# A change to a kernel

A Trainium2 kernel in Tile for eight cores. Each change is traced through the code before it is run; then its result is given, and at the end why.

## The reference

~~~python
import numpy as np
import jax
import jax.numpy as jnp
def _softmax(x, axis=-1):
    return jax.nn.softmax(x, axis=axis)
def _gelu(x):
    return jax.nn.gelu(x, approximate=True)
def _silu(x):
    return jax.nn.silu(x)
def _sigmoid(x):
    return jax.nn.sigmoid(x)
def _layernorm(x, axis=-1, eps=1e-5):
    m = jnp.mean(x, axis=axis, keepdims=True)
    v = jnp.var(x, axis=axis, keepdims=True)
    return (x - m) / jnp.sqrt(v + eps)
def _scatter_add(tgt, idx, src, axis=0):
    return tgt.at[idx].add(src)
def _segment_sum(src, seg, n):
    return jax.ops.segment_sum(src, seg, n)
kernel_name = 'mk_adj_preln_d2_adj_512_3f3451'
def setup_float32(seed: int = 0):
    np.random.seed(seed)
    _w = jnp.asarray
    def _rec_inputs():
        import jax
        import jax.numpy as jnp
        _gk = jax.random.key(0)
        x = -0.0002928 + 1 * jax.random.normal(jax.random.fold_in(_gk, 1), (32, 512, 512), jnp.float32)
        _a = jax.random.bernoulli(jax.random.fold_in(_gk, 2), 0.0078125, (512, 512))
        _af = _a.astype(jnp.float32)
        adj = _af
        return x, adj
    x, adj = _rec_inputs()
    def _L0_gnn_setup():
        import jax, jax.numpy as jnp
        import numpy as np
        B, N, D, H = (4, 2048, 512, 8)
        HD = D // H
        key = jax.random.key(0)
        ks = jax.random.split(key, 10)
        x = jax.random.normal(ks[0], (B, N, D), dtype=jnp.float32)
        adj = (jax.random.uniform(ks[1], (N, N)) < 0.1).astype(jnp.float32)
        s = 1.0 / np.sqrt(D)
        Wq = jax.random.normal(ks[2], (D, D), dtype=jnp.float32) * s
        Wk = jax.random.normal(ks[3], (D, D), dtype=jnp.float32) * s
        Wv = jax.random.normal(ks[4], (D, D), dtype=jnp.float32) * s
        Wo = jax.random.normal(ks[5], (D, D), dtype=jnp.float32) * s
        bq = jnp.zeros((D,), jnp.float32)
        bk = jnp.zeros((D,), jnp.float32)
        bv = jnp.zeros((D,), jnp.float32)
        bo = jnp.zeros((D,), jnp.float32)
        return {'x': x, 'adj': adj, 'Wq': Wq, 'bq': bq, 'Wk': Wk, 'bk': bk, 'Wv': Wv, 'bv': bv, 'Wo': Wo, 'bo': bo}
    _L0_gnn_all = _L0_gnn_setup()
    _L0_gnn_in = {k: v for k, v in _L0_gnn_all.items() if k in ('Wq', 'bq', 'Wk', 'bk', 'Wv', 'bv', 'Wo', 'bo', )}
    del _L0_gnn_all
    def _L1_gnn_setup():
        import jax, jax.numpy as jnp
        import numpy as np
        ALPHA = 0.2
        key = jax.random.key(0)
        k0, k1, k2, k3 = jax.random.split(key, 4)
        B, N, C, F = (64, 1024, 512, 512)
        x = jax.random.normal(k0, (B, N, C), dtype=jnp.float32)
        W = jax.random.normal(k1, (C, F), dtype=jnp.float32) * (1.414 / np.sqrt(C + F))
        a = jax.random.normal(k2, (2 * F, 1), dtype=jnp.float32) * (1.414 / np.sqrt(2 * F + 1))
        beta = jnp.ones((1,), dtype=jnp.float32)
        mask = (jax.random.uniform(k3, (N, N)) < 0.3).astype(jnp.float32)
        return {'x': x, 'W': W, 'a': a, 'beta': beta, 'mask': mask}
    _L1_gnn_all = _L1_gnn_setup()
    _L1_gnn_in = {k: v for k, v in _L1_gnn_all.items() if k in ('W', 'a', 'beta', )}
    del _L1_gnn_all
    return {
        "x": x,
        "adj": adj,
        "L0_gnn_Wq": _L0_gnn_in["Wq"],
        "L0_gnn_bq": _L0_gnn_in["bq"],
        "L0_gnn_Wk": _L0_gnn_in["Wk"],
        "L0_gnn_bk": _L0_gnn_in["bk"],
        "L0_gnn_Wv": _L0_gnn_in["Wv"],
        "L0_gnn_bv": _L0_gnn_in["bv"],
        "L0_gnn_Wo": _L0_gnn_in["Wo"],
        "L0_gnn_bo": _L0_gnn_in["bo"],
        "L1_gnn_W": _L1_gnn_in["W"],
        "L1_gnn_a": _L1_gnn_in["a"],
        "L1_gnn_beta": _L1_gnn_in["beta"],
    }
def reference_float32(x, adj, L0_gnn_Wq, L0_gnn_bq, L0_gnn_Wk, L0_gnn_bk, L0_gnn_Wv, L0_gnn_bv, L0_gnn_Wo, L0_gnn_bo, L1_gnn_W, L1_gnn_a, L1_gnn_beta):
    import jax
    import jax.numpy as jnp
    def _L0_gnn_ref(x, adj, Wq, bq, Wk, bk, Wv, bv, Wo, bo):
        import jax, jax.numpy as jnp
        import numpy as np
        B, N, D, H = (4, 2048, 512, 8)
        HD = D // H
        b, n, d = x.shape
        q = (x @ Wq + bq).reshape(b, n, H, HD)
        k = (x @ Wk + bk).reshape(b, n, H, HD)
        v = (x @ Wv + bv).reshape(b, n, H, HD)
        scores = jnp.einsum('bqhd,bkhd->bhqk', q, k) / jnp.sqrt(jnp.float32(HD))
        scores = scores + (1.0 - adj)[None, None, :, :] * -1000000000.0
        attn = jax.nn.softmax(scores, axis=-1)
        out = jnp.einsum('bhqk,bkhd->bqhd', attn, v).reshape(b, n, d)
        return out @ Wo + bo
    def _L1_gnn_ref(x, W, a, beta, mask):
        import jax, jax.numpy as jnp
        import numpy as np
        ALPHA = 0.2
        F_ = W.shape[1]
        h = jnp.einsum('bnc,cf->bnf', x, W)
        a1, a2 = (a[:F_, 0], a[F_:, 0])
        s1 = jnp.einsum('bnf,f->bn', h, a1)
        s2 = jnp.einsum('bnf,f->bn', h, a2)
        e = jax.nn.leaky_relu(s1[:, :, None] + s2[:, None, :], negative_slope=ALPHA)
        e = e * mask[None, :, :]
        att = jax.nn.softmax(e, axis=2)
        h_prime = jnp.einsum('bij,bjf->bif', att, h)
        return jax.nn.elu(h_prime + beta * h)
    h = jnp.maximum(_layernorm(x, axis=-1), 0.0)
    x = x + _L0_gnn_ref(h, adj, L0_gnn_Wq, L0_gnn_bq, L0_gnn_Wk, L0_gnn_bk, L0_gnn_Wv, L0_gnn_bv, L0_gnn_Wo, L0_gnn_bo)
    h = jnp.maximum(_layernorm(x, axis=-1), 0.0)
    x = x + _L1_gnn_ref(h, L1_gnn_W, L1_gnn_a, L1_gnn_beta, adj)
    return x
def setup_inputs():
    return {k: jnp.asarray(v).astype(jnp.bfloat16) for k, v in setup_float32(0).items()}
def reference(**inputs):
    out = reference_float32(**{k: v.astype(jnp.float32) for k, v in inputs.items()})
    return jax.tree.map(lambda v: v.astype(jnp.bfloat16), out)
~~~

## The kernel

This version passes the check below.

~~~python
import concourse.bass as bass
import concourse.tile as tile
from concourse import mybir
from concourse.replica_groups import get_cc_xor_peer_info
F32 = mybir.dt.float32
BF = mybir.dt.bfloat16
ACT = mybir.ActivationFunctionType
ALU = mybir.AluOpType
PSUM = bass.MemoryType.PSUM
B, N, D, H, HD = 4, 512, 512, 8, 64
T = 4
def input_shard_spec():
    return {"x": (("core_a", "core_b", "hbm"), None, None)}
def kernel(tc, ins, outs):
    nc = tc.nc
    out = outs[0]
    x_d = ins["x"]
    with (
        tc.tile_pool(name="const", bufs=1) as cst,
        tc.tile_pool(name="work", bufs=2) as wk,
        tc.tile_pool(name="small", bufs=4) as sm,
        tc.tile_pool(name="gath", bufs=1, space=bass.MemoryType.DRAM) as gp,
        tc.tile_pool(name="ps", bufs=2, space=PSUM) as ps,
    ):
        def mm_ps(shape=(128, 512), dt=F32, name="mm"):
            return ps.tile(list(shape), dt, tag="mm", bufs=4, name=name)
        xs = []
        for b in range(B):
            xt = cst.tile([128, T, D], BF, name=f"x{b}")
            xs.append(xt)
        for t in range(0, T, 2):
            nc.sync.dma_start(out=xs[0][:, t : t + 2, :], in_=x_d[0].rearrange("(p t) d -> p t d", t=T)[:, t : t + 2, :])
        def wload(key, eng):
            w = cst.tile([128, T, D], BF, name="w_" + key)
            eng.dma_start(out=w[:], in_=ins[key].rearrange("(t p) d -> p t d", p=128))
            return w
        wv = wload("L0_gnn_Wv", nc.scalar)
        adj = wk.tile([128, T, N], BF, tag="E", name="adj")
        nc.scalar.dma_start(out=adj[:], in_=ins["adj"].rearrange("(p t) k -> p t k", t=T))
        wq = wload("L0_gnn_Wq", nc.sync)
        wk_ = wload("L0_gnn_Wk", nc.sync)
        cols = cst.tile([128, 3, T], BF, name="cols")
        for i, key in enumerate(("L0_gnn_bq", "L0_gnn_bk", "L0_gnn_bv")):
            nc.sync.dma_start(out=cols[:, i, :], in_=ins[key].rearrange("(t p) -> p t", p=128))
        nc.sync.dma_start(out=xs[1][:], in_=x_d[1].rearrange("(p t) d -> p t d", t=T))
        wo = wload("L0_gnn_Wo", nc.sync)
        w1 = wload("L1_gnn_W", nc.sync)
        nc.sync.dma_start(out=xs[2][:], in_=x_d[2].rearrange("(p t) d -> p t d", t=T))
        nc.sync.dma_start(out=xs[3][:], in_=x_d[3].rearrange("(p t) d -> p t d", t=T))
        bo_b = cst.tile([128, D], BF, name="bo_b")
        nc.sync.dma_start(out=bo_b[:], in_=ins["L0_gnn_bo"][:].unsqueeze(0).to_broadcast([128, D]))
        acol = cst.tile([128, 2, T], BF, name="acol")
        nc.sync.dma_start(out=acol[:], in_=ins["L1_gnn_a"].rearrange("(k t p) one -> p k (t one)", k=2, p=128))
        beta_b = cst.tile([128, 1], BF, name="beta_b")
        nc.sync.dma_start(out=beta_b[:], in_=ins["L1_gnn_beta"][:].unsqueeze(0).to_broadcast([128, 1]))
        ident = cst.tile([128, 128], BF, name="ident")
        nc.gpsimd.memset(ident[:], 1.0)
        nc.gpsimd.affine_select(
            out=ident[:], in_=ident[:], pattern=[[-1, 128]], compare_op=ALU.is_equal, fill=0.0, base=0, channel_multiplier=1
        )
        ones = cst.tile([128, 128], BF, name="ones")
        nc.vector.memset(ones[:], 1.0)
        nc.scalar.preload_act_table_set("natural_log_exp_and_others")
        eps = cst.tile([128, 1], F32, name="eps")
        nc.vector.memset(eps[:], 1e-5)
        colsf = cst.tile([128, 3, T], F32, name="colsf")
        betaf = cst.tile([128, 1], F32, name="betaf")
        Rall = cst.tile([128, B, H + 1, T], F32, name="Rall")
        adjT = cst.tile([128, T, N], BF, name="adjT")
        maskT = cst.tile([128, T, N], BF, name="maskT")
        ne8 = cst.tile([128, N], BF, name="ne8")
        emp = cst.tile([128, N], BF, name="emp")
        def prep_adj():
            nc.vector.tensor_copy(colsf[:], cols[:])
            nc.vector.tensor_copy(betaf[:], beta_b[:])
            for tk in range(T):
                p = mm_ps((128, T, 128), BF)
                for tq in range(T):
                    nc.tensor.transpose(p[:, tq, :], adj[:, tq, tk::T], ident[:])
                nc.vector.tensor_copy(adjT[:, tk, :], p[:].rearrange("p a b -> p (a b)"))
            dg = mm_ps()
            for tk in range(T):
                nc.tensor.matmul(dg[:], ones[:], adjT[:, tk, :], start=tk == 0, stop=tk == T - 1)
            nc.vector.tensor_scalar(ne8[:], dg[:], 0.5, 0.125, ALU.is_ge, ALU.mult)
            nc.vector.tensor_scalar(emp[:], dg[:], 0.5, None, ALU.is_lt)
            for tk in range(T):
                nc.vector.tensor_tensor(maskT[:, tk, :], adjT[:, tk, :], emp[:], ALU.max)
        bo2 = cst.tile([128, D], F32, name="bo2")
        wa = cst.tile([128, T, 2], BF, name="wa")
        wa1b = cst.tile([128, T, 128], BF, name="wa1b")
        def prep_late():
            bvb = cst.tile([128, T, 128], BF, name="bvb")
            for t in range(T):
                nc.vector.tensor_copy(bvb[:, t, :], cols[:, 2, t : t + 1].to_broadcast([128, 128]))
            p = mm_ps()
            for t in range(T):
                nc.tensor.matmul(p[:], bvb[:, t, :], wo[:, t, :], start=t == 0, stop=t == T - 1)
            nc.vector.tensor_tensor(bo2[:], p[:], bo_b[:], ALU.add)
            w1T = wk.tile([128, T, D], BF, tag="E2", bufs=1, name="w1T")
            for ft in range(T):
                p = mm_ps((128, T, 128), BF)
                for ct in range(T):
                    nc.tensor.transpose(p[:, ct, :], w1[:, ct, ft * 128 : (ft + 1) * 128], ident[:])
                nc.scalar.activation(w1T[:, ft, :], p[:].rearrange("p a b -> p (a b)"), ACT.Copy)
            p = mm_ps((128, T, 2))
            for ct in range(T):
                for ft in range(T):
                    nc.tensor.matmul(
                        p[:, ct, :], w1T[:, ft, ct * 128 : (ct + 1) * 128], acol[:, :, ft], start=ft == 0, stop=ft == T - 1
                    )
            nc.vector.tensor_copy(wa[:], p[:])
            for t in range(T):
                nc.vector.tensor_copy(wa1b[:, t, :], wa[:, t, 0:1].to_broadcast([128, 128]))
            for t in range(T):
                nc.gpsimd.tensor_tensor(xs[0][:, t, :], xs[0][:, t, :], bo2[:], ALU.add)
            yield
        ov = out.rearrange("(r b) (p t) d -> b p r t d", b=B, t=T)
        nsend = [0]
        def send(b, t0, w, y):
            sem = cc.sems[nsend[0]]
            nsend[0] += 1
            last = b == B - 1
            for arm in tc.SwitchCoreId([mybir.EngineType.Pool, mybir.EngineType.SP]):
                lr = arm.logical
                r = lr % 8
                base = lr - r
                nd = arm.node_id_4
                if last:
                    region = G3[:, t0 // w]
                else:
                    region = G[b][t0 // w]
                if r:
                    pi = get_cc_xor_peer_info(lr, r, node_id_4=nd)
                    dst = region[:, r - 1, :] if last else region[r - 1]
                    cc.remote_dma(
                        dst,
                        y[:, t0 : t0 + w, :].rearrange("p t d -> p (t d)"),
                        remote_sem=sem,
                        pid=pi.peer_pid,
                        routing_id=pi.peer_routing_id,
                        dma_engine_mask=pi.peer_dma_mask,
                    )
                else:
                    cc.wait_entry_barrier(synchronizes=[region])
                    tot = sum(
                        get_cc_xor_peer_info(base + k, k, node_id_4=nd).peer_dma_mask.bit_count() for k in range(1, 8)
                    )
                    nc.sync.dma_start(out=ov[b, :, 0, t0 : t0 + w, :], in_=y[:, t0 : t0 + w, :])
                    cc.wait_inc(sem, tot, acquire=[region])
                    if last:
                        nc.sync.dma_start(
                            out=ov[b, :, 1:8, t0 : t0 + w, :], in_=region.rearrange("p r (t d) -> p r t d", t=w)
                        )
                    else:
                        for k in range(7):
                            nc.sync.dma_start(
                                out=ov[b, :, k + 1, t0 : t0 + w, :],
                                in_=region[k].rearrange("p (t d) -> p t d", t=w),
                            )
        def ln_parts(n=T):
            st = sm.tile([128, T, 6], F32, tag="st", name="st")
            mv = sm.tile([128, T, 2], F32, tag="mv", name="mv")
            ve = sm.tile([128, T], F32, tag="ve", name="ve")
            rs = sm.tile([128, T], F32, tag="rs", name="rs")
            def stats(src, t):
                nc.vector.bn_stats(st[:, t, :], src[:, t, :])
                nc.vector.bn_aggr(mv[:, t, :], st[:, t, :])
            def rstd(sl):
                nc.scalar.activation(ve[:, sl], mv[:, sl, 1], ACT.Ln, bias=eps[:])
                nc.scalar.activation(rs[:, sl], ve[:, sl], ACT.Exp, scale=-0.5)
            def norm(src, dst, t):
                nc.vector.tensor_scalar(
                    dst[:, t, :], src[:, t, :], mv[:, t, 0:1], rs[:, t : t + 1], ALU.subtract, ALU.mult
                )
            return stats, rstd, norm
        def layernorm(src, dst):
            stats, rstd, norm = ln_parts()
            for t in range(T):
                stats(src, t)
            rstd(slice(0, T))
            for t in range(T):
                norm(src, dst, t)
        def layernorm_fine(src, dst, dstT):
            stats, rstd, norm = ln_parts()
            for t in range(T):
                stats(src, t)
                rstd(slice(t, t + 1))
                norm(src, dst, t)
                transpose_token(dst, dstT, t, True)
        def transpose_block(src, dst, dt, relu):
            p = mm_ps((128, T, 128), BF)
            for t in range(T):
                nc.tensor.transpose(p[:, t, :], src[:, t, dt * 128 : (dt + 1) * 128], ident[:])
            f = ACT.Relu if relu else ACT.Copy
            nc.scalar.activation(dst[:, dt, :], p[:].rearrange("p a b -> p (a b)"), f)
        def transpose_token(src, dst, t, relu):
            p = mm_ps((128, T, 128), BF)
            for dt in range(T):
                nc.tensor.transpose(p[:, dt, :], src[:, t, dt * 128 : (dt + 1) * 128], ident[:])
            f = ACT.Relu if relu else ACT.Copy
            nc.scalar.activation(dst[:, :, t * 128 : (t + 1) * 128], p[:], f)
        def project(out_ps, lhs, rhs):
            for dt in range(T):
                nc.tensor.matmul(out_ps, lhs(dt), rhs(dt), start=dt == 0, stop=dt == T - 1)
        st_a = {}
        st_o = {}
        def stage_a(b):
            hn = wk.tile([128, T, D], BF, tag="hn", bufs=1, name="hn")
            hT = wk.tile([128, T, N], BF, tag="hT", bufs=1, name="hT")
            if b == 0:
                layernorm_fine(xs[b], hn, hT)
            else:
                layernorm(xs[b], hn)
                yield
                for dt in range(T):
                    transpose_block(hn, hT, dt, True)
            yield
            QT = wk.tile([128, T, N], BF, tag="QT", name="QT")
            KT = wk.tile([128, T, N], BF, tag="KT", name="KT")
            V = wk.tile([128, T, H, HD + 1], BF, tag="V", name="V")
            st_a[b] = (QT, KT, V)
            nc.gpsimd.memset(V[:, :, :, HD : HD + 1], 1.0)
            def qk(m):
                sl = slice(m * 128, (m + 1) * 128)
                p = mm_ps()
                project(p[:], lambda dt: wq[:, dt, sl], lambda dt: hT[:, dt, :])
                nc.vector.scalar_tensor_tensor(QT[:, m, :], p[:], colsf[:, 0, m : m + 1], ne8[:], ALU.add, ALU.mult)
                p = mm_ps()
                project(p[:], lambda dt: wk_[:, dt, sl], lambda dt: hT[:, dt, :])
                nc.scalar.activation(KT[:, m, :], p[:], ACT.Identity, bias=colsf[:, 1, m : m + 1])
            def vproj(t):
                sl = slice(t * 128, (t + 1) * 128)
                p = mm_ps()
                project(p[:], lambda dt: hT[:, dt, sl], lambda dt: wv[:, dt, :])
                nc.scalar.activation(V[:, t, :, 0:HD], p[:].rearrange("p (h d) -> p h d", h=H), ACT.Copy)
            if b == 0:
                for t in range(T):
                    vproj(t)
                prep_adj()
                for m in range(T):
                    qk(m)
                return
            qk(0)
            yield
            for t in range(T):
                vproj(t)
                yield
            for m in range(1, T):
                qk(m)
                yield
            for t in range(T):
                nc.gpsimd.tensor_tensor(xs[b][:, t, :], xs[b][:, t, :], bo2[:], ALU.add)
        def stage_b(b):
            QT, KT, V = st_a[b]
            O = wk.tile([128, T, D], BF, tag="O", name="O")
            st_o[b] = O
            def scores(m):
                P = wk.tile([128, 2, T, N], BF, tag="P", bufs=3, name="P")
                for kt in range(T):
                    s = ps.tile([128, 2, N], F32, tag="s", bufs=2, name="s")
                    for a in range(2):
                        sl = slice(a * 64, a * 64 + 64)
                        nc.tensor.matmul(
                            s[:, a, :], KT[sl, m, kt * 128 : (kt + 1) * 128], QT[sl, m, :], start=True, stop=True
                        )
                    nc.scalar.activation(P[:, :, kt, :], s[:], ACT.Exp)
                eng = (nc.vector, nc.gpsimd if m % 2 == 0 else nc.vector)
                for a in range(2):
                    eng[a].tensor_tensor(P[:, a], P[:, a], maskT[:], ALU.mult)
                return P
            def av(m, a, P):
                h = 2 * m + a
                o = mm_ps((128, T, HD + 1))
                for qt in range(T):
                    for kt in range(T):
                        nc.tensor.matmul(
                            o[:, qt, :],
                            P[:, a, kt, qt * 128 : (qt + 1) * 128],
                            V[:, kt, h, :],
                            start=kt == 0,
                            stop=kt == T - 1,
                        )
                nc.vector.reciprocal(Rall[:, b, h, :], o[:, :, HD])
                nc.vector.tensor_tensor(
                    O[:, :, h * HD : (h + 1) * HD],
                    o[:, :, 0:HD],
                    Rall[:, b, h, :].unsqueeze(2).to_broadcast([128, T, HD]),
                    ALU.mult,
                )
            P = {0: scores(0)}
            yield
            P[1] = scores(1)
            yield
            av(0, 0, P[0])
            yield
            P[2] = scores(2)
            yield
            av(1, 0, P[1])
            av(0, 1, P[0])
            yield
            av(1, 1, P[1])
            P[3] = scores(3)
            yield
            av(2, 0, P[2])
            yield
            av(3, 0, P[3])
            yield
            av(2, 1, P[2])
            av(3, 1, P[3])
            yield
        def stage_c(b):
            O = st_o[b]
            OT = wk.tile([128, T, N], BF, tag="OT", bufs=1, name="OT")
            for dt in range(T):
                transpose_block(O, OT, dt, False)
            yield
            x2 = xs[b]
            last = b == B - 1
            for t in range(T):
                p = mm_ps()
                project(p[:], lambda dt: OT[:, dt, t * 128 : (t + 1) * 128], lambda dt: wo[:, dt, :])
                nc.vector.tensor_tensor(x2[:, t, :], p[:], x2[:, t, :], ALU.add)
            yield
            hx = wk.tile([128, T, D], BF, tag="hx", bufs=1, name="hx")
            hxT = wk.tile([128, T, N], BF, tag="hxT", bufs=1, name="hxT")
            if last:
                layernorm_fine(x2, hx, hxT)
            else:
                layernorm(x2, hx)
                yield
                for dt in range(T):
                    transpose_block(hx, hxT, dt, True)
            yield
            s2p = mm_ps((128, T, 2))
            for t in range(T):
                project(s2p[:, t, :], lambda dt: hxT[:, dt, t * 128 : (t + 1) * 128], lambda dt: wa[:, dt, :])
            s2 = sm.tile([128, T, 2], F32, tag="s2", name="s2")
            nc.vector.tensor_copy(s2[:], s2p[:])
            s1p = mm_ps()
            project(s1p[:], lambda dt: wa1b[:, dt, :], lambda dt: hxT[:, dt, :])
            E = wk.tile([128, T, N], BF, tag="E", name="E")
            E2 = wk.tile([128, T, N], BF, tag="E2", bufs=1, name="E2")
            for t in range(T):
                nc.vector.scalar_tensor_tensor(E[:, t, :], s1p[:], s2[:, t, 1:2], adjT[:, t, :], ALU.add, ALU.mult)
                if last:
                    nc.vector.tensor_scalar(E2[:, t, :], E[:, t, :], 0.2, None, ALU.mult)
                    nc.vector.tensor_tensor(E[:, t, :], E[:, t, :], E2[:, t, :], ALU.max)
                    nc.scalar.activation(E[:, t, :], E[:, t, :], ACT.Exp)
            if not last:
                nc.vector.tensor_scalar(E2[:], E[:], 0.2, None, ALU.mult)
                nc.vector.tensor_tensor(E[:], E[:], E2[:], ALU.max)
                nc.scalar.activation(E[:], E[:], ACT.Exp)
            yield
            hh = wk.tile([128, T, D], BF, tag="hh", bufs=1, name="hh")
            for t in range(T):
                p = mm_ps()
                project(p[:], lambda dt: hxT[:, dt, t * 128 : (t + 1) * 128], lambda dt: w1[:, dt, :])
                nc.scalar.activation(hh[:, t, :], p[:], ACT.Copy)
                if t == 1:
                    yield
            bh = wk.tile([128, T, D], BF, tag="bh", bufs=1, name="bh")
            nc.gpsimd.tensor_scalar(bh[:], hh[:], betaf[:], 0.0, ALU.mult, ALU.add)
            yield
            rp = mm_ps((128, T, 1))
            for it in range(T):
                project(rp[:, it, :], lambda jt: E[:, jt, it * 128 : (it + 1) * 128], lambda jt: ones[:, 0:1])
            nc.vector.reciprocal(Rall[:, b, H, :], rp[:, :, 0])
            y = wk.tile([128, T, D], BF, tag="y", name="y")
            ex = wk.tile([128, T, D], BF, tag="ex", bufs=1, name="ex")
            for it in range(T):
                p = mm_ps()
                project(p[:], lambda jt: E[:, jt, it * 128 : (it + 1) * 128], lambda jt: hh[:, jt, :])
                nc.vector.scalar_tensor_tensor(
                    y[:, it, :], p[:], Rall[:, b, H, it : it + 1], bh[:, it, :], ALU.mult, ALU.add
                )
                nc.scalar.activation(ex[:, it, :], y[:, it, :], ACT.Exp)
                nc.vector.tensor_scalar(ex[:, it, :], ex[:, it, :], 1.0, -1.0, ALU.min, ALU.add)
                nc.vector.tensor_tensor(y[:, it, :], y[:, it, :], ex[:, it, :], ALU.max)
                (nc.gpsimd if b < B - 1 else nc.vector).tensor_tensor(y[:, it, :], y[:, it, :], x2[:, it, :], ALU.add)
                if b == B - 1:
                    send(b, it, 1, y)
                elif it % 2 == 1:
                    yield
            if b < B - 1:
                st_y[b] = y
        st_y = {}
        def interleave(main, nmain, fill, nfill):
            done = 0
            k = 0
            for _ in main:
                k += 1
                while done < nfill and done * nmain < k * nfill:
                    if next(fill, None) is StopIteration:
                        break
                    done += 1
            for _ in fill:
                pass
        def alternate(*gens):
            gens = list(gens)
            while gens:
                for g in list(gens):
                    try:
                        next(g)
                        yield
                    except StopIteration:
                        gens.remove(g)
        G = [[gp.tile([7, 128, 2 * D], BF, name=f"G{b}_{c}") for c in range(2)] for b in range(B - 1)]
        G3 = cst.tile([128, T, 7, D], BF, name="G3")
        with tc.collective(
            replica_groups=[list(range(8))],
            shared_outs=[G3[:]] + [g[:] for gb in G for g in gb],
            sems=2 * (B - 1) + T,
        ) as cc:
            for _ in stage_a(0):
                pass
            for b in range(B):
                fills = []
                if b:
                    fills.append(stage_c(b - 1))
                if b + 1 < B:
                    fills.append(stage_a(b + 1))
                if b == 0:
                    fills.append(prep_late())
                nf = 9 * (b > 0) + 10 * (b + 1 < B)
                interleave(stage_b(b), 9, alternate(*fills), nf)
                if b:
                    for c in range(2):
                        send(b - 1, 2 * c, 2, st_y[b - 1])
            for _ in stage_c(B - 1):
                pass
~~~

## The check

Each version is built for the chip and then run in the instruction-level simulator with its race detector on. The run must end, and the outputs must be finite and agree with the reference within bounds. A version can fail by a data race, a semaphore race, a deadlock, NaN or inf, wrong values, a read of memory that it has not written, or a refusal by the build. The simulator fills memory that was never written with NaN and refuses most reads of bytes that still belong to an earlier tile. Tile gives a tile its slot at its first write; tiles of one tag take their slots in the order in which the code first writes them, while other ready work may be reordered; a deadlock over slots is found when the kernel is built.

## Change 1, to the kernel above

~~~diff
--- before.py
+++ after.py
@@ -8,6 +8,8 @@
 ALU = mybir.AluOpType
 PSUM = bass.MemoryType.PSUM
 B, N, D, H, HD = 4, 512, 512, 8, 64
+MM, TR = 1.05, 0.27
+POOL_HEADS = ()
 T = 4
 def input_shard_spec():
     return {"x": (("core_a", "core_b", "hbm"), None, None)}
@@ -96,6 +98,7 @@
             for t in range(T):
                 nc.tensor.matmul(p[:], bvb[:, t, :], wo[:, t, :], start=t == 0, stop=t == T - 1)
             nc.vector.tensor_tensor(bo2[:], p[:], bo_b[:], ALU.add)
+            yield MM
             w1T = wk.tile([128, T, D], BF, tag="E2", bufs=1, name="w1T")
             for ft in range(T):
                 p = mm_ps((128, T, 128), BF)
@@ -209,73 +212,89 @@
             hT = wk.tile([128, T, N], BF, tag="hT", bufs=1, name="hT")
             if b == 0:
                 layernorm_fine(xs[b], hn, hT)
+                yield 4 * TR
             else:
                 layernorm(xs[b], hn)
-                yield
+                yield 0
                 for dt in range(T):
                     transpose_block(hn, hT, dt, True)
-            yield
+                    yield TR
             QT = wk.tile([128, T, N], BF, tag="QT", name="QT")
             KT = wk.tile([128, T, N], BF, tag="KT", name="KT")
             V = wk.tile([128, T, H, HD + 1], BF, tag="V", name="V")
             st_a[b] = (QT, KT, V)
             nc.gpsimd.memset(V[:, :, :, HD : HD + 1], 1.0)
-            def qk(m):
+            def q_unit(m):
                 sl = slice(m * 128, (m + 1) * 128)
                 p = mm_ps()
                 project(p[:], lambda dt: wq[:, dt, sl], lambda dt: hT[:, dt, :])
                 nc.vector.scalar_tensor_tensor(QT[:, m, :], p[:], colsf[:, 0, m : m + 1], ne8[:], ALU.add, ALU.mult)
+            def k_unit(m):
+                sl = slice(m * 128, (m + 1) * 128)
                 p = mm_ps()
                 project(p[:], lambda dt: wk_[:, dt, sl], lambda dt: hT[:, dt, :])
                 nc.scalar.activation(KT[:, m, :], p[:], ACT.Identity, bias=colsf[:, 1, m : m + 1])
-            def vproj(t):
+            def v_unit(t):
                 sl = slice(t * 128, (t + 1) * 128)
                 p = mm_ps()
                 project(p[:], lambda dt: hT[:, dt, sl], lambda dt: wv[:, dt, :])
                 nc.scalar.activation(V[:, t, :, 0:HD], p[:].rearrange("p (h d) -> p h d", h=H), ACT.Copy)
             if b == 0:
                 for t in range(T):
-                    vproj(t)
+                    v_unit(t)
+                yield 4 * MM
                 prep_adj()
-                for m in range(T):
-                    qk(m)
-                return
-            qk(0)
-            yield
-            for t in range(T):
-                vproj(t)
-                yield
-            for m in range(1, T):
-                qk(m)
-                yield
-            for t in range(T):
-                nc.gpsimd.tensor_tensor(xs[b][:, t, :], xs[b][:, t, :], bo2[:], ALU.add)
+                for m in range(2):
+                    q_unit(m)
+                    k_unit(m)
+                yield 4 * MM
+            else:
+                q_unit(0)
+                yield MM
+                k_unit(0)
+                yield MM
+                for t in range(T):
+                    v_unit(t)
+                    yield MM
+                q_unit(1)
+                yield MM
+                k_unit(1)
+                for t in range(T):
+                    nc.gpsimd.tensor_tensor(xs[b][:, t, :], xs[b][:, t, :], bo2[:], ALU.add)
+                yield MM
+            for m in (2, 3):
+                q_unit(m)
+                yield MM
+                k_unit(m)
+                yield MM
         def stage_b(b):
             QT, KT, V = st_a[b]
             O = wk.tile([128, T, D], BF, tag="O", name="O")
             st_o[b] = O
-            def scores(m):
-                P = wk.tile([128, 2, T, N], BF, tag="P", bufs=3, name="P")
-                for kt in range(T):
-                    s = ps.tile([128, 2, N], F32, tag="s", bufs=2, name="s")
+            P = {}
+            def score(i):
+                m, kt = divmod(i, T)
+                if kt == 0:
+                    P[m] = wk.tile([128, 2, T, N], BF, tag="P", bufs=3, name="P")
+                s = ps.tile([128, 2, N], F32, tag="s", bufs=2, name="s")
+                for a in range(2):
+                    sl = slice(a * 64, a * 64 + 64)
+                    nc.tensor.matmul(
+                        s[:, a, :], KT[sl, m, kt * 128 : (kt + 1) * 128], QT[sl, m, :], start=True, stop=True
+                    )
+                nc.scalar.activation(P[m][:, :, kt, :], s[:], ACT.Exp)
+                if kt == T - 1:
                     for a in range(2):
-                        sl = slice(a * 64, a * 64 + 64)
-                        nc.tensor.matmul(
-                            s[:, a, :], KT[sl, m, kt * 128 : (kt + 1) * 128], QT[sl, m, :], start=True, stop=True
-                        )
-                    nc.scalar.activation(P[:, :, kt, :], s[:], ACT.Exp)
-                eng = (nc.vector, nc.gpsimd if m % 2 == 0 else nc.vector)
-                for a in range(2):
-                    eng[a].tensor_tensor(P[:, a], P[:, a], maskT[:], ALU.mult)
-                return P
-            def av(m, a, P):
-                h = 2 * m + a
+                        eng = nc.gpsimd if (m, a) in POOL_HEADS else nc.vector
+                        eng.tensor_tensor(P[m][:, a], P[m][:, a], maskT[:], ALU.mult)
+            def av(h):
+                m, a = divmod(h, 2)
                 o = mm_ps((128, T, HD + 1))
                 for qt in range(T):
                     for kt in range(T):
                         nc.tensor.matmul(
                             o[:, qt, :],
-                            P[:, a, kt, qt * 128 : (qt + 1) * 128],
+                            P[m][:, a, kt, qt * 128 : (qt + 1) * 128],
                             V[:, kt, h, :],
                             start=kt == 0,
                             stop=kt == T - 1,
@@ -287,50 +306,31 @@
                     Rall[:, b, h, :].unsqueeze(2).to_broadcast([128, T, HD]),
                     ALU.mult,
                 )
-            P = {0: scores(0)}
-            yield
-            P[1] = scores(1)
-            yield
-            av(0, 0, P[0])
-            yield
-            P[2] = scores(2)
-            yield
-            av(1, 0, P[1])
-            av(0, 1, P[0])
-            yield
-            av(1, 1, P[1])
-            P[3] = scores(3)
-            yield
-            av(2, 0, P[2])
-            yield
-            av(3, 0, P[3])
-            yield
-            av(2, 1, P[2])
-            av(3, 1, P[3])
-            yield
+            return score, av
         def stage_c(b):
+            last = b == B - 1
             O = st_o[b]
             OT = wk.tile([128, T, N], BF, tag="OT", bufs=1, name="OT")
             for dt in range(T):
                 transpose_block(O, OT, dt, False)
-            yield
+                yield TR
             x2 = xs[b]
-            last = b == B - 1
             for t in range(T):
                 p = mm_ps()
                 project(p[:], lambda dt: OT[:, dt, t * 128 : (t + 1) * 128], lambda dt: wo[:, dt, :])
                 nc.vector.tensor_tensor(x2[:, t, :], p[:], x2[:, t, :], ALU.add)
-            yield
+                yield MM
             hx = wk.tile([128, T, D], BF, tag="hx", bufs=1, name="hx")
             hxT = wk.tile([128, T, N], BF, tag="hxT", bufs=1, name="hxT")
             if last:
                 layernorm_fine(x2, hx, hxT)
+                yield 4 * TR
             else:
                 layernorm(x2, hx)
-                yield
+                yield 0
                 for dt in range(T):
                     transpose_block(hx, hxT, dt, True)
-            yield
+                    yield TR
             s2p = mm_ps((128, T, 2))
             for t in range(T):
                 project(s2p[:, t, :], lambda dt: hxT[:, dt, t * 128 : (t + 1) * 128], lambda dt: wa[:, dt, :])
@@ -350,22 +350,21 @@
                 nc.vector.tensor_scalar(E2[:], E[:], 0.2, None, ALU.mult)
                 nc.vector.tensor_tensor(E[:], E[:], E2[:], ALU.max)
                 nc.scalar.activation(E[:], E[:], ACT.Exp)
-            yield
+            yield MM
             hh = wk.tile([128, T, D], BF, tag="hh", bufs=1, name="hh")
+            bh = wk.tile([128, T, D], BF, tag="bh", bufs=1, name="bh")
             for t in range(T):
                 p = mm_ps()
                 project(p[:], lambda dt: hxT[:, dt, t * 128 : (t + 1) * 128], lambda dt: w1[:, dt, :])
                 nc.scalar.activation(hh[:, t, :], p[:], ACT.Copy)
-                if t == 1:
-                    yield
-            bh = wk.tile([128, T, D], BF, tag="bh", bufs=1, name="bh")
-            nc.gpsimd.tensor_scalar(bh[:], hh[:], betaf[:], 0.0, ALU.mult, ALU.add)
-            yield
+                nc.gpsimd.tensor_scalar(bh[:, t, :], hh[:, t, :], betaf[:], 0.0, ALU.mult, ALU.add)
+                yield MM
             rp = mm_ps((128, T, 1))
             for it in range(T):
                 project(rp[:, it, :], lambda jt: E[:, jt, it * 128 : (it + 1) * 128], lambda jt: ones[:, 0:1])
             nc.vector.reciprocal(Rall[:, b, H, :], rp[:, :, 0])
             y = wk.tile([128, T, D], BF, tag="y", name="y")
+            st_y[b] = y
             ex = wk.tile([128, T, D], BF, tag="ex", bufs=1, name="ex")
             for it in range(T):
                 p = mm_ps()
@@ -376,55 +375,73 @@
                 nc.scalar.activation(ex[:, it, :], y[:, it, :], ACT.Exp)
                 nc.vector.tensor_scalar(ex[:, it, :], ex[:, it, :], 1.0, -1.0, ALU.min, ALU.add)
                 nc.vector.tensor_tensor(y[:, it, :], y[:, it, :], ex[:, it, :], ALU.max)
-                (nc.gpsimd if b < B - 1 else nc.vector).tensor_tensor(y[:, it, :], y[:, it, :], x2[:, it, :], ALU.add)
-                if b == B - 1:
+                (nc.vector if last else nc.gpsimd).tensor_tensor(y[:, it, :], y[:, it, :], x2[:, it, :], ALU.add)
+                if last:
                     send(b, it, 1, y)
-                elif it % 2 == 1:
-                    yield
-            if b < B - 1:
-                st_y[b] = y
+                yield MM
         st_y = {}
-        def interleave(main, nmain, fill, nfill):
-            done = 0
-            k = 0
-            for _ in main:
-                k += 1
-                while done < nfill and done * nmain < k * nfill:
-                    if next(fill, None) is StopIteration:
-                        break
-                    done += 1
-            for _ in fill:
-                pass
-        def alternate(*gens):
-            gens = list(gens)
-            while gens:
-                for g in list(gens):
-                    try:
-                        next(g)
-                        yield
-                    except StopIteration:
-                        gens.remove(g)
+        def pull(gen, n):
+            for _ in range(n):
+                w = next(gen, None)
+                if w is None:
+                    return
+                yield w
+        def chain(*parts):
+            for g, n in parts:
+                yield from pull(g, n)
+        ALL = 99
         G = [[gp.tile([7, 128, 2 * D], BF, name=f"G{b}_{c}") for c in range(2)] for b in range(B - 1)]
         G3 = cst.tile([128, T, 7, D], BF, name="G3")
-        with tc.collective(
+        with tc.manual_schedule(engines={mybir.EngineType.PE}), tc.collective(
             replica_groups=[list(range(8))],
             shared_outs=[G3[:]] + [g[:] for gb in G for g in gb],
             sems=2 * (B - 1) + T,
         ) as cc:
-            for _ in stage_a(0):
+            gA = {b: stage_a(b) for b in range(B)}
+            gC = {}
+            for _ in pull(gA[0], 3):
                 pass
+            spill = None
             for b in range(B):
-                fills = []
+                score, av = stage_b(b)
+                parts = [(gA[b], 4)]
+                total = 4 * MM
+                nxt = gA.get(b + 1)
                 if b:
-                    fills.append(stage_c(b - 1))
-                if b + 1 < B:
-                    fills.append(stage_a(b + 1))
-                if b == 0:
-                    fills.append(prep_late())
-                nf = 9 * (b > 0) + 10 * (b + 1 < B)
-                interleave(stage_b(b), 9, alternate(*fills), nf)
+                    c = gC[b - 1] = stage_c(b - 1)
+                    total += 8 * TR + 13 * MM
+                if nxt:
+                    total += 4 * TR + 8 * MM
+                if b and nxt:
+                    parts += [(nxt, 5), (c, 8), (nxt, 2), (c, 5), (nxt, 1), (c, 5), (nxt, 2), (c, 4), (nxt, 3)]
+                elif nxt:
+                    late = prep_late()
+                    total += 2 * MM
+                    parts += [(nxt, 7), (late, 1), (nxt, 3), (late, ALL), (nxt, 3)]
+                else:
+                    parts += [(c, ALL)]
+                fill = chain(*parts)
+                done = 0.0
+                for i in range(16):
+                    score(i)
+                    if 1 <= i < 3 and spill:
+                        spill(5 + i)
+                    if i >= 2:
+                        m, r = divmod(i - 2, 4)
+                        if i >= 6 and r < 2:
+                            av(2 * (m - 1) + r)
+                    while done < total * (i + 1) / 16:
+                        w = next(fill, None)
+                        if w is None:
+                            break
+                        done += w
+                for _ in fill:
+                    pass
+                spill = av
                 if b:
-                    for c in range(2):
-                        send(b - 1, 2 * c, 2, st_y[b - 1])
+                    for c2 in range(2):
+                        send(b - 1, 2 * c2, 2, st_y[b - 1])
+            for h in (6, 7):
+                spill(h)
             for _ in stage_c(B - 1):
                 pass
~~~

### Trace

1. The diff, hunk by hunk.
   - Constants `MM`, `TR` and an empty `POOL_HEADS`.
   - `prep_late` gets `yield MM` after the `bo2` write.
   - `stage_a` is cut into q, k and v units with weighted yields. Tags touched: hn, hT, QT, KT, V and PSUM tag mm.
   - `stage_b` becomes `score(i)` and `av(h)` over a dict `P`. Tags: P (bufs 3), s (bufs 2), mm, O.
   - `stage_c` gets finer yields, `bh` is written per t, and `st_y[b]` is set early.
   - The driver becomes `pull`, `chain`, `manual_schedule` on PE and `spill`. Send semaphores are untouched.

2. Generator counts.
   - `stage_a(0)` yields `4 * TR`, `4 * MM`, `4 * MM`, which are the 3 of `pull(gA[0], 3)`. Then q2, k2, q3, k3 make 4.
   - `stage_a(b>0)` yields 0, four TR, q0, k0, four v, q1, k1: 13, then 4.
   - The nxt pulls are 7+3+3 = 13 at b=0, and 5+2+1+2+3 = 13 at b=1,2.
   - `stage_c` yields 4 + 4 + 1 + 4 + 1 + 4 + 4 = 22, and the parts take 8+5+5+4 = 22.
   - No statement follows a last yield in either generator, so nothing is left unemitted.

3. Does a zero or bare yield end a generator early? `yield 0` gives w = 0, which is not None, so it passes both tests. The last `yield` of `prep_late` gives None and `pull` returns. By then the `wa`, `wa1b` and `xs[0]` lines have been emitted, so only an empty tail is dropped.

4. Are QT and KT written before `score` reads them? `score(0..7)` needs m=0,1, finished in the 3 or 13 units of the iteration before. `score(8)` needs m=2. At b=0 the total is 4.2+1.08+8.4+2.1 = 15.78, so the target after i=7 is 7.89, beyond the 4.2 of the four gA units. At b=1 the total is 29.49, 1.843 a step, so the four units are out by i=1. At b=3 the total is 20.01, 1.25 a step, and they are out by i=2. Every m=2 and m=3 unit comes first.

5. P slots, three of them, with PE held in code order. A `score` two trips after a P's first Exp needs that Exp done, since s has two buffers. So the old P must be free by then.
   - `av(0)`, `av(1)` come at i=6,7; `av(2)`, `av(3)` at 10,11; `av(4)`, `av(5)` at 14,15. Heads 6,7 are spilled at i=1,2 of the next b.
   - P[3] (i=12) replaces P[0], last read at i=7.
   - The next b's P[0] replaces P[1], last read at 11. Its P[1] (i=4) replaces P[2], last read at 15.
   - Its P[2] (i=8) replaces the old P[3], last read by spill at i=2.
   - All displaced readers precede the writer in code, so no cycle over P forms.
   - Readiness: `av(0)` at i=6 needs the mask multiply emitted at i=3, and `av(2)` at i=10 needs that of i=7.

6. Does `stage_c(b-1)` read O before heads 6 and 7 are written? At b=1, i=2, spill(7) is emitted before the fill loop. Work done is then 4.2. The five nxt units bring 5.28, below 5.53, and only then does the first c unit start. At b=2 the total is the same. At b=3 c starts at i=3. After the loop `for h in (6, 7): spill(h)` precedes `stage_c(3)`. The margin at b=1 is within one i, but the order inside it is fixed: spill stands above the `while`.

7. Does the closure belong to the right batch? `av` closes over the `b`, `P`, `V` and `O` of its own `stage_b` call, so `spill = av` keeps the earlier batch's tiles. `m, a = divmod(h, 2)` gives (3,0) and (3,1).

8. V, QT and KT have two slots. V(b+1) takes V(b-1), last read by spill(7) at i=2 of iteration b. V(b+1)'s memset is in nxt's sixth unit, after c's 8, hence later. QT and KT of b-1 are last read at i=15 of iteration b-1. Closed.

9. hT has one slot. hT(b+1) is written in nxt units 2 to 5, while q2..k3 of gA[b] read hT(b). `parts = [(gA[b], 4)]` comes first in the chain, so all four readers are ahead. hn(b) was read by transposes an iteration earlier.

10. The other tags.
    - O(b) is first written at i=6, replacing O(b-2), read by `stage_c(b-2)` in iteration b-1.
    - E2's single slot passes from w1T, whose matmuls are in iteration 0, to `stage_c(0)` in iteration 1.
    - E(1) takes the adj slot, read in `prep_adj`.
    - OT, hx, hxT, hh, bh and ex serve one c at a time. y(2) displaces y(0), sent at the end of iteration 1.

11. PSUM: mm takes 4 banks and s takes 2×2, together 8. Does an mm tile live across a yield and hold PE behind a reader that needs later PE work? dg, o, s1p, s2p, rp and every p are filled and evacuated inside one unit, and their evacuators need only earlier PE results. s1p's reader needs s2, whose copy needs the earlier s2p. No circular wait. Accumulation groups sharing a bank (o, s2p, rp and the (128, T, 2) p of `prep_late`) still run one after the other, so no group is open while another starts. The Trainium skill's PSUM page warns of just two open groups in one bank and quadrant; that does not arise.

12. Residual: `bo2` is written by late's first unit, after nxt 7. gA[1]'s `xs += bo2` is unit 13, after it. `xs[0] += bo2` is in late, and `stage_c(0)` comes next iteration. layernorm's reads of xs precede the add in code, so values are right. `wa` and `wa1b` also precede `stage_c(0)`, because `for _ in fill` drains iteration 0.

13. New operand forms: `bh[:, t, :]` from `hh[:, t, :]` on gpsimd is SBUF to SBUF with a per-partition scalar. With `POOL_HEADS` empty the mask multiplies are on VectorE, two SBUF inputs both starting at partition 0. The Trainium skill's VectorE hang needs inputs from different quadrants, which is not the case.

14. Sends: `nsend` still counts 6 + 4 = 10 = `2 * (B - 1) + T`. `st_y[b-1]` is set and y fully emitted before `send(b-1, ...)`, and the last batch sends after its `y + x2`. How `manual_schedule` is built is not in the printed lines, but its effect (PE in code order) meets a code order already shown feasible.

15. Weighing: the riskiest access is c's read of O heads 6,7 at b=1, closed by spill(7) standing above the fill loop. The next is P's slot, closed by spill at i=1,2 before i=8. No fault was met; the forecast is a pass, the remaining doubt being `manual_schedule` itself.

Verdict before the run: it passes the check (chance of passing: 84 in 100).

### Result

The version passed the check.

## Why change 1 passed

A near version produced NaN or inf:

~~~text
concourse.bass_interp.WorkerFailure: Worker process crashed during simulation: 1 (exit code 1), 2 (exit code 1), 3 (exit code 1), 4 (exit code 1), 5 (exit code 1), 6 (exit code 1), 7 (exit code 1), 8 (exit code 1)
Worker 1 raised bass_rust.NonfiniteError: mm_761 has 32768 nan elements, 50%
(The other workers' errors are in this exception's `raised`, and on stderr.)
~~~

From that version to this one:

~~~diff
--- before.py
+++ after.py
@@ -414,5 +414,5 @@
                     total += 4 * TR + 8 * MM
                 if b and nxt:
-                    parts += [(c, 8), (nxt, 7), (c, 5), (nxt, 1), (c, 5), (nxt, 2), (c, 4), (nxt, 3)]
+                    parts += [(nxt, 5), (c, 8), (nxt, 2), (c, 5), (nxt, 1), (c, 5), (nxt, 2), (c, 4), (nxt, 3)]
                 elif nxt:
                     late = prep_late()
@@ -425,7 +425,7 @@
                 for i in range(16):
                     score(i)
+                    if 1 <= i < 3 and spill:
+                        spill(5 + i)
                     if i >= 2:
-                        if i < 4 and spill:
-                            spill(4 + i)
                         m, r = divmod(i - 2, 4)
                         if i >= 6 and r < 2:
~~~

The weakest place is O's last block. Batch b-1's heads 6 and 7 are now computed in iteration b by `spill(5 + i)`, while `stage_c(b-1)` transposes O in the fill. In the check's simulator memory never written is NaN, and here transposes of O placed in the code before the writer take what is there.

In the near version spill(6) ran at i=2 and spill(7) at i=3, with `(c, 8)` first. At b=1 the total is 29.49. After the four gA units the work is 4.2 and the target at i=2 is 5.53. Four TR units bring it to 5.28, so all four `transpose_block(O, OT, dt, False)` were emitted at i=2, before spill(7). Block dt=3 holds heads 6 and 7, and only head 7 was still unwritten, so half its 128 partitions, 64 × 512 = 32768 elements, was NaN: the message's count and 50%. That `mm_761` is this tile is likely; the message does not name it.

In the passing version `if 1 <= i < 3 and spill:` puts spill(7) at i=2 above the fill `while`. `(nxt, 5)` also delays c: its first unit (dt=0) comes at the end of i=2, and dt=3 at i=3. By the printed arithmetic either edit alone would put spill(7) ahead of dt=3 (not run).

The trace in hindsight. Step 6 decided it: it asked whether `stage_c(b-1)` reads O before heads 6 and 7 exist, and closed that with spill(7) at i=2 standing above the `while`, plus 4.2, 5.28 and 5.53. These recount correctly, as do 29.49, 20.01 and 15.78, and the 13 and 22 units of step 2. The near version broke at this very place. Step 14 left `manual_schedule` open; its body is not printed, and the pass settles that the build and the simulator accept it here, nothing about the chip. Step 5's claim that no cycle over P forms is also borne out by the absence of a build deadlock.

To carry over. When a producer is moved into the next iteration beside a weighted fill that consumes its output, run the work counter step by step and check that the producer is emitted before the exact unit that reads its last slice.
